# A change to a kernel

A Trainium2 kernel in raw Bass. Each change is traced through the code before it is run; then its result is given, and at the end why.

## The inputs

From the reference program:

~~~python
kernel_name = 'mk_flamingo_gated_d2_seqx_r4_0ba456'
~~~

The reference program's inputs, by name, type and shape:

~~~text
x: float32 [4, 512, 512]
ctx_512: float32 [4, 512, 128]
g_xattn: float32 [2]
g_ffn: float32 [2]
L0_xattn_Wq: float32 [128, 128]
L0_xattn_Wk: float32 [128, 128]
L0_xattn_gamma_raw: float32 []
L0_ffn_w_gate: float32 [2048, 512]
L0_ffn_w_up: float32 [2048, 512]
L0_ffn_w_down: float32 [512, 2048]
L1_xattn_Wc: float32 [512, 512]
L1_xattn_bc: float32 [512]
L1_ffn_gate_kernel: float32 [512, 8]
L1_ffn_w0_kernel: float32 [8, 512, 1024]
L1_ffn_w1_kernel: float32 [8, 512, 1024]
L1_ffn_wo_kernel: float32 [8, 1024, 512]
~~~

## The kernel

This version passes the check below. Parts that the changes do not touch are left out, as marked.

~~~python
from contextlib import ExitStack
import concourse.bass as bass
from concourse import mybir
P = 128
NB, S, D = 4, 512, 512
DC = 128
TPB = S // P
NT = NB * TPB
I = 2048
BLK = 32
TOPK = int(S * 0.3)
NH, HD = 16, 32
# ... lines 13 to 32 left out
AX = mybir.AxisListType.X
def beyond(step, n):
    return not isinstance(step, int) or step > n
def bass_flamingo(nc, x, ctx_512, g_xattn, g_ffn, Wq, Wk, gamma_raw, w_gate, w_up, w_down,
                  Wc, bc, gate_kernel, w0, w1, wo, out):
    with ExitStack() as stack:
# ... lines 39 to 42 left out
        PS = stack.enter_context(nc.psum_tensor("PS", [P, 8 * 512], F32))
        bank = [PS[:, i * 512:(i + 1) * 512] for i in range(8)]
        X = sb("X", [P, NT * D], F32)
# ... lines 46 to 56 left out
        rstd = sb("rstd", [P, NT], F32)
        nmr = sb("nmr", [P, NT], F32)
        R1 = sb("R1", [P, 16384], F32)
        R2 = sb("R2", [P, 12288], F32)
        R3 = sb("R3", [P, 8192], F32)
        wring = sb("wring", [P, 4 * CH], F32)
        x_in = sem("x_in"); c_in = sem("c_in"); w_in = sem("w_in"); par_in = sem("par_in")
        id0 = sem("id0"); id_ready = sem("id_ready"); coef_ready = sem("coef_ready")
        ln_stats = sem("ln_stats"); ln_pow = sem("ln_pow"); ln_ready = sem("ln_ready")
        ln_step = sem("ln_step"); bit_step = sem("bit_step"); cand_ready = sem("cand_ready")
        dve_counts = sem("dve_counts"); act_counts = sem("act_counts"); fin_step = sem("fin_step")
        tg_ready = sem("tg_ready")
        wt_ps = sem("wt_ps"); wt_sb = sem("wt_sb")
        ht_ps = sem("ht_ps"); ht_sb = sem("ht_sb"); qk_ps = sem("qk_ps"); qk_sb = sem("qk_sb")
        sim_ps = sem("sim_ps"); sim_sb = sem("sim_sb"); sig_sb = sem("sig_sb")
        a_ready = sem("a_ready")
        at_ps = sem("at_ps"); x1_done = sem("x1_done"); lin = sem("lin")
        stored = sem("stored")
        HT, QT, KT = ([R3[:, 1024 * k + 512 * n:1024 * k + 512 * n + 512] for n in range(2)] for k in range(3))
        WQK = R3[:, 5120:5376]
        WT = R3[:, 5376:5632]
        s1 = R3[:, 5632:5648]
        s2 = R3[:, 5648:5664]
        def ints(k):
            return R3[:, 5700 + 16 * k:5716 + 16 * k].bitcast(I32)
        key, bit, cand, flip, cbits, keep, one = (ints(k) for k in range(7))
        bits = [bit, ints(7)]
        cfloat = cbits.bitcast(F32)
        cnt = R3[:, 5700 + 16 * 8:5716 + 16 * 8]
        junk = R3[:, 0:NT * S // 2].bitcast(BF16)
        A = R2[:, 0:8192]
        SIM = R1[:, 0:8192]
        SIG = R1[:, 8192:16384]
        WGU = R2[:, 0:8192].bitcast(BF16)
        WDT = R2[:, 8192:12288].bitcast(BF16)
        wy = [R3[:, 0:UNIT], R3[:, 6144:6144 + UNIT]]
        wc = R3[:, UNIT:2 * UNIT]
        wb = R3[:, 2 * UNIT:2 * UNIT + UNIT // 2].bitcast(BF16)
        wam = R3[:, 5120:5184]
        wpow = R3[:, 5184:5248]
        wsc = [R3[:, 5248 + 64 * n:5312 + 64 * n] for n in range(2)]
        wri = [R3[:, 5376 + 64 * n:5440 + 64 * n] for n in range(2)]
        bz = R1[:, 8192:8704]
        bf8 = R1[:, 8704:8960].bitcast(F8)
        bq = R1[:, 8960:9472].bitcast(BF16)
        bzb = R1[:, 9472:9728].bitcast(BF16)
        bzt = [R1[:, 9728:9984].bitcast(BF16), R1[:, 13184:13440].bitcast(BF16)]
        bsg = R1[:, 9984:11008]
        bin_ = R1[:, 11008:12032]
        bib = R1[:, 12032:12544].bitcast(BF16)
        bit2 = R1[:, 12544:13056].bitcast(BF16)
        bam = R1[:, 13056:13088]
        bpw = R1[:, 13088:13120]
        bsc = R1[:, 13120:13152]
        bri = R1[:, 13152:13184]
        raw_first = sem("raw_first"); raw_in = sem("raw_in"); raw_up = sem("raw_up")
        raw_down = sem("raw_down"); wf_step = sem("wf_step"); wri_ready = sem("wri_ready")
        wy_ready = sem("wy_ready"); wq_step = sem("wq_step"); wb_ready = sem("wb_ready")
        wtr_ps = sem("wtr_ps"); wtr_sb = sem("wtr_sb")
        z_ready = sem("z_ready"); q_step = sem("q_step"); zb_ready = sem("zb_ready"); zt_ps = sem("zt_ps")
        zt_sb = sem("zt_sb"); gu_ps = sem("gu_ps"); silu_sb = sem("silu_sb")
        inter_ready = sem("inter_ready")
        ib_ready = sem("ib_ready"); it_ps = sem("it_ps"); it_sb = sem("it_sb"); down_ps = sem("down_ps")
        down_half = sem("down_half")
        x2_done = sem("x2_done")
        LEAD, LAG, RINGP = 24, 4, 12
        STEPS = NT * NH
        WCT = R3[:, 0:2048]
        BC = R3[:, 2048:2560]
        WCR = R3[:, 2560:4608]
        KTA = wring[:, :].bitcast(F16)
        cks = R1[:, 8192:9216].bitcast(F16)
        SX = [R1[:, 2048 * n:2048 * n + 2048] for n in range(2)]
        qs = R1[:, 4096:5120].bitcast(F16)
        QTH = [R1[:, 5120 + 1024 * n:6144 + 1024 * n].bitcast(F16) for n in range(3)]
        PT = [R2[:, 6144 + 512 * n:6656 + 512 * n] for n in range(RINGP)]
        sel = R1[:, 13440:13696].bitcast(BF16)
        mp = R1[:, 13696:13760].bitcast(BF16)
        mask = R1[:, 13760:13764]
        RM = [R1[:, 13824 + 256 * n:14080 + 256 * n].bitcast(BF16) for n in range(2)]
# ... lines 137 to 144 stand in the diff
        vo_step = sem("vo_step"); mask_set = sem("mask_set")
        cz_ready = sem("cz_ready"); qhi = sem("qhi"); qlo = sem("qlo"); qt_ps = sem("qt_ps")
        qt_sb = sem("qt_sb")
        s_ps = sem("s_ps"); max_done = sem("max_done"); mp_step = sem("mp_step"); mt_ps = sem("mt_ps")
        rm_done = sem("rm_done")
        st_ps = sem("st_ps"); exp_done = sem("exp_done"); pv_ps = sem("pv_ps"); sx_done = sem("sx_done"); sx_step = sem("sx_step")
        sum_ps = sem("sum_ps"); rs_done = sem("rs_done"); onorm = sem("onorm")
        wc_ps = sem("wc_ps"); wc_used = sem("wc_used"); xb_done = sem("xb_done"); tbc_set = sem("tbc_set")
        XS = nc.dram_tensor("slot_rows", [NSLOT * SLOT, 2 * D], F16)
        YS = nc.dram_tensor("slot_out", [NSLOT * SLOT, D], F32)
        zeros = R2[:, 8192:8192 + D].bitcast(F16)
        upper = sb("upper", [P, P], F32)
        ones = sb("ones", [P, P], F32)
        ZHL = R1[:, 0:8192].bitcast(F16)
        GK = R2[:, 0:32]
        dz = [R2[:, 512 + 512 * n:1024 + 512 * n] for n in range(2)]
        dzt = [R2[:, 1536 + 512 * n:2048 + 512 * n] for n in range(2)]
        LG = R2[:, 2560:2688]
        rt = lambda n, w=128: R2[:, 3072 + 128 * n:3072 + 128 * n + w]
        wts = sb("wts", [P, 2, NT], F32)
        posi = sb("posi", [P, 2 * NT], I32)
        slot_expert = sb("slot_expert", [P, 24], I32)
        iot = sb("iot", [P, 24 * 8], I32)
        WSL = [R2[:, 0:12288].bitcast(F16), R1[:, 0:12288].bitcast(F16)]
        ZT = [R1[:, 12288 + 1024 * n:13312 + 1024 * n].bitcast(F16) for n in range(2)]
        zin = [R1[:, 14336 + 1024 * n:15360 + 1024 * n].bitcast(F16) for n in range(2)]
        IH = R3[:, 0:1024].bitcast(F16)
        IL = R3[:, 1024:2048].bitcast(F16)
        SL = [R3[:, 2048 + 512 * n:2560 + 512 * n] for n in range(2)]
        IT = [R3[:, 3072 + 512 * n:3584 + 512 * n] for n in range(2)]
        ysb = [R3[:, 4096 + 1024 * n:5120 + 1024 * n] for n in range(2)]
        raw = ([wring[:, k * CH:(k + 1) * CH] for k in range(4)]
               + [R3[:, 6144 + k * CH:6144 + (k + 1) * CH] for k in range(2)])
        zero_set = sem("zero_set"); xs_zero = sem("xs_zero"); const_step = sem("const_step")
        wraw_in = [sem(f"wraw_in{k}") for k in range(RING)]
        cut_hi = sem("cut_hi"); cut_lo = sem("cut_lo"); gk_in = sem("gk_in")
        dz_ready = sem("dz_ready"); dhi = sem("dhi"); dlo = sem("dlo"); dzt_ps = sem("dzt_ps")
        dzt_sb = sem("dzt_sb")
        lg_ps = sem("lg_ps"); lg_sb = sem("lg_sb"); rstep = sem("rstep"); gap = sem("gap")
        gap_exp = sem("gap_exp")
        count_ps = sem("count_ps"); placed = sem("placed"); routed = sem("routed")
        scattered = sem("scattered")
        zin_in = [sem(f"zin_in{n}") for n in range(2)]
        slz_ps = sem("slz_ps"); slz_act = sem("slz_act"); slz_dve = sem("slz_dve"); h_ps = sem("h_ps")
        sl_sb = sem("sl_sb"); it32 = sem("it32"); ih_sb = sem("ih_sb"); il_sb = sem("il_sb")
        y_ps = sem("y_ps")
        d_ps = sem("d_ps")
        y_act = sem("y_act"); y_dve = sem("y_dve"); y_out = [sem(f"y_out{n}") for n in range(2)]
        gathered = [sem(f"gathered{t}") for t in range(NT)]
        half_added = sem("half_added"); x4_done = sem("x4_done")
        block = stack.enter_context(nc.Block())
        def count_from_one(engine, *sems):
            for s in sems:
                engine.sem_inc(s, 1)
        def sp_load(sp):
            sp.dma_start(C[:, :].rearrange("p (b t d) -> p b t d", b=NB, t=TPB),
                         ctx_512.rearrange("b (t p) d -> p b t d", p=P)).then_inc(c_in, 16)
            sp.dma_start(WQK.rearrange("p (w d) -> p w d", w=2)[:, 0, :], Wq).then_inc(w_in, 16)
            sp.dma_start(WQK.rearrange("p (w d) -> p w d", w=2)[:, 1, :], Wk).then_inc(w_in, 16)
            sp.dma_start(par[:, 0:2], g_xattn.partition_broadcast(P)).then_inc(par_in, 16)
            sp.dma_start(par[:, 2:4], g_ffn.partition_broadcast(P)).then_inc(par_in, 16)
            sp.dma_start(par[:, 4:5], gamma_raw.partition_broadcast(P)).then_inc(par_in, 16)
            for b in range(NB):
                sp.dma_start(X[:, b * TPB * D:(b + 1) * TPB * D].rearrange("p (t d) -> p t d", t=TPB),
                             x[b].rearrange("(t p) d -> p t d", p=P)).then_inc(x_in, 16)
        def pool_consts(pool):
            nc.gpsimd.memset(ident[:], 0.0).then_inc(id0, 1)
            nc.gpsimd.memset(mhalf[:], -0.5).then_inc(id0, 1)
            pool.wait_ge(id0, 1)
            nc.gpsimd.affine_select(out=ident[:], in_=ident[:], compare_op=ALU.not_equal, fill=1.0, base=0,
                                    pattern=[[-1, P]], channel_multiplier=1).then_inc(id0, 1)
            pool.wait_ge(id0, 3)
            nc.gpsimd.tensor_copy(ident_b[:], ident[:]).then_inc(id_ready, 1)
            nc.gpsimd.tensor_copy(ident_h[:], ident[:]).then_inc(id_ready, 1)
        def dve_moments(v, t):
            nc.vector.bn_stats(stats[:, bass.ds(t * 6, 6)], X[:, bass.ds(t * D, D)]).then_inc(ln_stats, 1)
        def ln_tiles(part):
            return slice(NT - 1, NT) if part else slice(0, NT - 1)
        def dve_ln_var(v, n, part):
            half, c, at = stats[:, :].rearrange("p (t k) -> p k t", k=6), ln_tiles(part), (2 * n + part) * 6
# ... lines 225 to 488 left out
        def dve_b_weights(v):
            n = UNIT // BLK
            def front(u, b, raw_u):
# ... lines 492 to 496 left out
                nc.vector.tensor_reduce(wam, blocks(raw_u), AX, ALU.max, apply_absolute_value=True).then_inc(wf_step, 1)
# ... lines 498 to 596 left out
        def quantize_act(v, src, n, dst, base, done):
            nb = n // BLK
            am, pw, sc, ri = bam[:, 0:nb], bpw[:, 0:nb], bsc[:, 0:nb], bri[:, 0:nb]
            nc.vector.tensor_reduce(am, blocks(src), AX, ALU.max, apply_absolute_value=True).then_inc(q_step, 1)
# ... lines 601 to 741 left out
                nc.scalar.copy(bzt[b], bank[6].bitcast(BF16)[:, 0:512]).then_inc(zt_sb, 1)
            def silu(i, half):
                h = 2 * i + half
                for n in range(2):
                    act.wait_ge(gu_ps, 4 * h + 2 * n + 1)
                    if beyond(h, 0):
                        act.wait_ge(inter_ready, 2 * h + n - 1)
                    nc.scalar.activation(bsg[:, n * 512:(n + 1) * 512], bank[n], ACT.Silu).then_inc(silu_sb, 1)
            def icopy(i, half):
                h = 2 * i + half
                act.wait_ge(it_ps, h + 1)
                if half:
                    act.wait_ge(down_half, i + 1)
                elif beyond(i, 0):
                    act.wait_ge(down_ps, i)
                nc.scalar.copy(bit2, bank[4].bitcast(BF16)).then_inc(it_sb, 1)
            def body(i, b, last=False):
                if not last:
                    norm(i + 2)
                silu(i, 1)
                icopy(i, 0)
                zcopy(i + 1, 1 - b)
                silu(i + 1, 0)
                icopy(i, 1)
            act.wait_ge(ln_ready, 2)
            norm(0)
            norm(1)
            zcopy(0, 0)
            silu(0, 0)
            body(0, 0)
            with act.Fori(0, NT // 2 - 2) as m:
                body(2 * m + 1, 1)
                body(2 * m + 2, 0)
            body(NT - 3, 1)
            body(NT - 2, 0, last=True)
            silu(NT - 1, 1)
            icopy(NT - 1, 0)
            act_projection(act)
            icopy(NT - 1, 1)
        def sp_c(sp):
            sp.wait_ge(wtr_ps, 24)
            sp.dma_start(WCR.rearrange("p (t i) -> p t i", t=4), Wc.rearrange("(t p) i -> p t i", p=P)).then_inc(wc_in, 16)
            sp.dma_start(BC, bc.partition_broadcast(P)).then_inc(wc_in, 16)
        def pool_sums(pool):
            pool.wait_ge(const_step, 4)
            pool.wait_ge(wc_in, 32)
            pool.wait_ge(tg_ready, 2)
            nc.gpsimd.tensor_scalar(TBC, BC, tg[:, 1:2], None, ALU.mult).then_inc(tbc_set, 1)
            pool.wait_ge(tbc_set, 1)
            for u in range(NT * NG):
                i, g = u // NG, u % NG
                if g == 1:
                    xt = X[:, i * D:(i + 1) * D]
                    pool.wait_ge(qhi, i * 2 + 2)
                    pool.wait_ge(cz_ready, i + 1)
                    pool.wait_ge(sx_done, u)
                    nc.gpsimd.tensor_tensor(xt, xt, TBC, ALU.add).then_inc(xb_done, 1)
                    pool.wait_ge(xb_done, i + 1)
                to = SX[i % 2][:, g * 512:(g + 1) * 512]
                for c in range(1, 4):
                    pool.wait_ge(exp_done, u * 4 + c + 1)
                    if c == 1:
                        if u:
                            pool.wait_ge(sx_done, u)
                        if g == 0 and i > 1:
                            pool.wait_ge(sum_ps, i - 1)
                        nc.gpsimd.tensor_tensor(to, PT[u * 4 % RINGP], PT[(u * 4 + 1) % RINGP], ALU.add).then_inc(sx_step, 1)
                    else:
                        pool.wait_ge(sx_step, u * 2 + c - 1)
                        nc.gpsimd.tensor_tensor(to, to, PT[(u * 4 + c) % RINGP], ALU.add).then_inc(
                            sx_step if c == 2 else sx_done, 1)
        def dve_c(v):
            dve_ln_scale(v, 2)
            nc.vector.tensor_reduce(mask, ident[:, :].rearrange("p (q j) -> p j q", j=4), AX, ALU.add).then_inc(mask_set, 1)
            v.wait_ge(ln_ready, 3)
            def low(i):
                v.wait_ge(qhi, i * 2 + 2)
                v.wait_ge(cz_ready, i + 1)
                nc.vector.tensor_tensor(parts(qs, 2), heads(cz), parts(qs, 0), ALU.subtract).then_inc(qlo, 1)
                v.wait_ge(qlo, i * 2 + 1)
# ... lines 822 to 832 stand in the diff
                v.wait_ge(mt_ps, i)
                nc.vector.tensor_scalar(part(0), m, -1.0, None, ALU.mult).then_inc(mp_step, 1)
                v.wait_ge(mp_step, i * 4 + 1)
                nc.vector.scalar_tensor_tensor(out=r, in0=m, scalar=-1.0, in1=part(0), op0=ALU.mult,
                                               op1=ALU.subtract).then_inc(mp_step, 1)
                v.wait_ge(mp_step, i * 4 + 2)
                nc.vector.tensor_copy(part(1), r).then_inc(mp_step, 1)
                v.wait_ge(mp_step, i * 4 + 3)
                nc.vector.tensor_tensor(part(2), r, part(1), ALU.subtract).then_inc(mp_step, 1)
            def spread_max(i):
                v.wait_ge(mt_ps, i + 1)
                if i > 1:
                    v.wait_ge(st_ps, (i - 1) * NH)
                nc.vector.tensor_tensor(RM[i % 2].rearrange("p (j s) -> p j s", j=4),
                                        bank[7].bitcast(BF16)[:, 0:P].unsqueeze(1).broadcast_to([P, 4, P]),
                                        mask.unsqueeze(2).broadcast_to([P, 4, P]), ALU.mult).then_inc(rm_done, 1)
            def invert(i, q):
                v.wait_ge(sum_ps, i + 1)
                v.wait_ge(onorm, i)
                nc.vector.reciprocal(rcp[:, q * P:(q + 1) * P], bank[7][:, q * P:(q + 1) * P]).then_inc(rs_done, 1)
            def normalise(i):
                v.wait_ge(rs_done, i * 4 + 4)
                v.wait_ge(pv_ps, (i + 1) * NH)
                v.wait_ge(wc_ps, i)
                nc.vector.tensor_tensor(cot, bank[5 + i % 2], rcp, ALU.mult).then_inc(onorm, 1)
            def residual(i):
                v.wait_ge(wc_ps, i + 1)
                v.wait_ge(xb_done, i + 1)
                xt = X[:, i * D:(i + 1) * D]
                nc.vector.scalar_tensor_tensor(out=xt, in0=bank[7], scalar=tg[:, 1:2], in1=xt, op0=ALU.mult,
                                               op1=ALU.add).then_inc(wc_used, 1)
                v.wait_ge(wc_used, i + 1)
                nc.vector.bn_stats(stats[:, i * 6:(i + 1) * 6], xt).then_inc(ln_stats, 1)
            v.wait_ge(wc_in, 32)
            v.wait_ge(wct_ps, 4)
            v.wait_ge(mask_set, 1)
            v.wait_ge(vo_step, 6)
            low(0)
            for n in range(8):
                peak(n)
            low(1)
            for n in range(8, NH):
                peak(n)
            split(0)
            spread_max(0)
            for n in range(NH, LEAD):
                peak(n)
            low(2)
            for i in range(NT):
                for s in range(NH):
# ... lines 883 to 900 stand in the diff
            normalise(NT - 1)
            residual(NT - 1)
        def act_c(act):
            def high(i):
                act.wait_ge(qlo, i * 2)
                act.wait_ge(qt_ps, i * 2)
                xt = X[:, i * D:(i + 1) * D]
                for n in (0, 1):
                    nc.scalar.activation(parts(qs, n), heads(xt), ACT.Identity, bias=nmr[:, i:i + 1],
                                         scale=rstd[:, i:i + 1]).then_inc(qhi, 1)
                nc.scalar.activation(cz, xt, ACT.Identity, bias=nmr[:, i:i + 1],
                                     scale=rstd[:, i:i + 1]).then_inc(cz_ready, 1)
            def qcopy(i, half):
                act.wait_ge(qt_ps, i * 2 + half + 1)
                if i > 2:
                    act.wait_ge(st_ps, (i - 2) * NH)
                nc.scalar.copy(QTH[i % 3][:, 1024 * half:1024 * half + 1024], bank[7].bitcast(F16)).then_inc(qt_sb, 1)
            def exps(k):
                act.wait_ge(st_ps, k + 1)
                if k >= RINGP:
                    act.wait_ge(pv_ps, k - RINGP + 1)
                    act.wait_ge(sx_done, (k - RINGP) // 4 + 1)
                nc.scalar.activation(PT[k % RINGP], bank[3 + k % 2], ACT.Exp, scale=QK_SCALE).then_inc(exp_done, 1)
            act.wait_ge(ln_ready, 3)
            act.wait_ge(wct_ps, 4)
            high(0)
            qcopy(0, 0)
            qcopy(0, 1)
            high(1)
            qcopy(1, 0)
            qcopy(1, 1)
            high(2)
            for i in range(NT):
                for s in range(NH):
                    exps(i * NH + s)
                    if s == 0 and i + 2 < NT:
                        qcopy(i + 2, 0)
                    if s == 2 and i + 2 < NT:
                        qcopy(i + 2, 1)
                    if s == 5 and i + 3 < NT:
                        high(i + 3)
        def pe_c(pe):
            def queries(i, half):
                pe.wait_ge(qlo, i * 2 + 2)
                for h in range(8):
                    mm = nc.tensor.transpose(bank[7].bitcast(F16)[:, h * P:(h + 1) * P],
                                             qs[:, (half * 8 + h) * P:(half * 8 + h + 1) * P], ident_h[:])
                mm.then_inc(qt_ps, 1)
            def scores(n):
                i, h = n // NH, n % NH
                pe.wait_ge(qt_sb, i * 2 + h // 8 + 1)
                if n > 2:
                    pe.wait_ge(max_done, n - 2)
                at = i // TPB * 2048 + h // 4 * 512
                nc.tensor.matmul(bank[n % 3], QTH[i % 3][:, h * P:(h + 1) * P], KTA[:, at:at + 512], start=True,
                                 stop=True).then_inc(s_ps, 1)
            def mturn(i):
                pe.wait_ge(mp_step, i * 4 + 4)
                nc.tensor.transpose(bank[7].bitcast(BF16)[:, 0:P], mp, ident_b[:]).then_inc(mt_ps, 1)
            def scores_t(k):
                i, g, c = k // NH, k % NH // 4, k % 4
                pe.wait_ge(rm_done, i + 1)
                if k > 1:
                    pe.wait_ge(exp_done, k - 1)
                to = bank[3 + k % 2]
                at = i // TPB * 2048 + g * 512 + c * P
                nc.tensor.matmul(to, sel[:, g * P:(g + 1) * P], RM[i % 2], start=True, stop=False)
                nc.tensor.matmul(to, KTA[:, at:at + P], QTH[i % 3][:, g * 512:(g + 1) * 512], start=False,
                                 stop=True).then_inc(st_ps, 1)
            def values(k):
                i, g, c = k // NH, k % NH // 4, k % 4
                pe.wait_ge(exp_done, k + 1)
                if k % NH == 0 and i > 1:
                    pe.wait_ge(onorm, i - 1)
                at = (i // TPB * TPB + c) * DC + g * HD
                for j in range(4):
                    mm = nc.tensor.matmul(bank[5 + i % 2][32 * j:32 * j + 32, g * P:(g + 1) * P], C[:, at:at + HD],
                                          PT[k % RINGP][:, j * P:(j + 1) * P], start=(c == 0), stop=(c == 3))
                mm.then_inc(pv_ps, 1)
            def sums(i):
                pe.wait_ge(sx_done, (i + 1) * NG)
                p = SX[i % 2].rearrange("p (g j s) -> p g j s", j=4, s=P)
                for j in range(4):
                    mm = nc.tensor.matmul(bank[7][32 * j:32 * j + 32, :], ones[:, 0:32], p[:, :, j, :], start=True, stop=True)
                mm.then_inc(sum_ps, 1)
            def project(i):
                pe.wait_ge(onorm, i + 1)
                for k in range(4):
                    mm = nc.tensor.matmul(bank[7], cot[:, k * P:(k + 1) * P], WCT[:, k * D:(k + 1) * D],
                                          start=(k == 0), stop=(k == 3))
                mm.then_inc(wc_ps, 1)
            queries(0, 0)
            pe.wait_ge(qt_sb, 1)
            queries(0, 1)
            pe.wait_ge(kt_sb, 2 * NB + 1)
            pe.wait_ge(wct_sb, 1)
            for n in range(NH):
                scores(n)
            pe.wait_ge(qt_sb, 2)
            queries(1, 0)
            pe.wait_ge(qt_sb, 3)
            queries(1, 1)
            pe.wait_ge(qt_sb, 4)
            mturn(0)
            for n in range(NH, LEAD):
                scores(n)
            for i in range(NT):
                for s in range(NH):
                    k = i * NH + s
                    scores_t(k)
                    if k + LEAD < STEPS:
                        scores(k + LEAD)
                    if k % 2 and k > LAG:
                        values(k - 1 - LAG)
# ... lines 1015 to 1035 stand in the diff
            sums(NT - 1)
            project(NT - 1)
        def sp_zero(sp):
            sp.wait_ge(zero_set, 1)
            sp.dma_start(XS[:, :].rearrange("(p r) n -> p r n", p=P),
                         zeros.unsqueeze(1).broadcast_to([P, NSLOT * SLOT // P, 2 * D])).then_inc(xs_zero, 16)
        def chunk_place(w, c):
            at = (c % 4) * 6 * CH + (c // 4) * 2 * CH
            return w[:, at:at + CH], w[:, at + CH:at + 2 * CH]
        def act_cut(act, s, n, c):
            act.wait_ge(wraw_in[c % RING], s * 32 + (c // RING) * 16 + 16)
            nc.scalar.activation(chunk_place(WSL[n], c)[0], raw[c % RING], ACT.Copy, scale=WSCALE).then_inc(cut_hi, 1)
        def dve_cut(v, s, n, c):
            hi, lo = chunk_place(WSL[n], c)
            v.wait_ge(cut_hi, s * NCH + c + 1)
            nc.vector.scalar_tensor_tensor(out=lo, in0=raw[c % RING], scalar=WSCALE, in1=hi, op0=ALU.mult,
                                           op1=ALU.subtract).then_inc(cut_lo, 1)
        def pool_d_consts(pool):
            nc.gpsimd.memset(ones[:], 1.0).then_inc(const_step, 1)
            nc.gpsimd.memset(upper[:], 1.0).then_inc(const_step, 1)
            pool.wait_ge(const_step, 2)
            nc.gpsimd.affine_select(out=upper[:], in_=upper[:], compare_op=ALU.is_gt, fill=0.0, base=0,
                                    pattern=[[1, P]], channel_multiplier=-1).then_inc(const_step, 1)
            nc.gpsimd.iota(iot[:, 0:128], pattern=[[0, NT], [1, NE]], base=0, channel_multiplier=0).then_inc(const_step, 1)
            pool.wait_ge(const_step, 4)
        def pool_route_tables(pool):
            pool.wait_ge(dhi, NT)
            pool.wait_ge(lg_sb, 2)
            nc.gpsimd.tensor_copy(rt(0), iot[:, 0:128]).then_inc(const_step, 1)
            pool.wait_ge(const_step, 5)
            nc.gpsimd.iota(iot[:, 0:64], pattern=[[0, NE], [SLOT, 8]], base=0, channel_multiplier=0).then_inc(const_step, 1)
            pool.wait_ge(const_step, 6)
            nc.gpsimd.tensor_copy(rt(1, 64), iot[:, 0:64]).then_inc(const_step, 1)
            pool.wait_ge(const_step, 7)
            nc.gpsimd.iota(iot[:, 0:192], pattern=[[1, 24], [0, NE]], base=0, channel_multiplier=0).then_inc(const_step, 1)
            pool.wait_ge(const_step, 8)
            nc.gpsimd.tensor_copy(rt(2, 192), iot[:, 0:192]).then_inc(const_step, 1)
        def dve_route(v):
            dve_ln_scale(v, 3)
            v.wait_ge(ln_ready, 4)
            def prep(i, b):
                if beyond(i, 1):
                    v.wait_ge(dzt_ps, i - 1)
                    v.wait_ge(dlo, i - 1)
                    v.wait_ge(dhi, i - 1)
                nc.vector.tensor_scalar(dz[b], X[:, bass.ds(i * D, D)], rstd[:, bass.ds(i, 1)], nmr[:, bass.ds(i, 1)],
                                        ALU.mult, ALU.add).then_inc(dz_ready, 1)
            def low(i, b):
                v.wait_ge(dhi, i + 1)
                v.wait_ge(dz_ready, i + 1)
                nc.vector.tensor_tensor(ZHL[:, bass.ds(i * 1024 + 512, 512)], dz[b], ZHL[:, bass.ds(i * 1024, 512)],
                                        ALU.subtract).then_inc(dlo, 1)
            def logits(i, b):
                v.wait_ge(lg_ps, i + 2)
                nc.vector.tensor_copy(LG[:, bass.ds(i * NE, NE)], bank[2 + b][:, 0:NE]).then_inc(lg_sb, 1)
            prep(0, 0)
            prep(1, 1)
            low(0, 0)
            with v.Fori(0, NT // 2 - 1) as m:
                for b in (1, 0):
                    i = 2 * m + 2 - b
                    prep(i + 1, 1 - b)
                    low(i, b)
                    logits(i - 1, 1 - b)
            low(NT - 1, 1)
            logits(NT - 2, 0)
            logits(NT - 1, 1)
            te = lambda ap: ap.rearrange("p (t e) -> p t e", e=NE)
            over_e = lambda ap: ap.unsqueeze(2).broadcast_to([P, NT, NE])
            step = [0]
            def after(ins):
                step[0] += 1
                ins.then_inc(rstep, 1)
                v.wait_ge(rstep, step[0])
            e_of, far_e, eq, pen, oh1, oh2, l2 = rt(0), rt(4), rt(5), rt(6), rt(7), rt(8), rt(9)
            m1, m2, i1 = rt(10, 16), rt(10)[:, 16:32], rt(10)[:, 32:48]
            dgap, egap, den = rt(10)[:, 48:64], rt(10)[:, 64:80], rt(10)[:, 80:96]
            both, pre, tot, inc, inc2 = rt(11), rt(12), rt(13), rt(14), rt(15)
            cmp, ns, cs, cs2, pos, pick, posf = rt(16), rt(18, 8), rt(18)[:, 8:16], rt(18)[:, 16:24], rt(19), rt(20), rt(21, 32)
            cmp3, ef = rt(22, 192), rt(24, 24)
# ... lines 1116 to 1118 left out
            for src, m, oh in ((LG, m1, oh1), (l2, m2, oh2)):
                after(nc.vector.tensor_reduce(m, te(src), AX, ALU.max))
                after(nc.vector.tensor_tensor(te(eq), te(src), over_e(m), ALU.is_equal))
                after(nc.vector.scalar_tensor_tensor(out=pen, in0=eq, scalar=-100.0, in1=far_e, op0=ALU.mult, op1=ALU.add))
                after(nc.vector.tensor_reduce(i1, te(pen), AX, ALU.min))
# ... lines 1124 to 1145 left out
            after(nc.vector.tensor_reduce(ns, c3, AX, ALU.add))
# ... lines 1147 to 1156 left out
            for k, oh in enumerate((oh1, oh2)):
                after(nc.vector.tensor_tensor(pick, pos, oh, ALU.mult))
                after(nc.vector.tensor_reduce(posf[:, k * NT:(k + 1) * NT], te(pick), AX, ALU.add))
# ... lines 1160 to 1163 left out
            after(nc.vector.tensor_reduce(ef, s3, AX, ALU.add))
# ... lines 1165 to 1537 left out
~~~

## The check

Each version is built for the chip and then run in the instruction-level simulator with its race detector on. The run must end, and the outputs must be finite and agree with the reference within bounds. A version can fail by a data race, a semaphore race, a deadlock, NaN or inf, wrong values, a read of memory that it has not written, or a refusal by the build. The simulator fills memory that was never written with NaN and refuses most reads of bytes that still belong to an earlier tile. The race detector takes semaphore waits and drains, with what follows from them, as order. Queue order serves between TensorE's matmuls and transposes, except in the row-tile case below; on another engine it does not order a compute instruction's write after an earlier compute instruction's read, whatever the distance. It also counts as data races, when nothing orders them, two engines on one PSUM bank and 32-partition quadrant, reads included; two matmuls from different row tiles of one tiling mode into one bank and quadrant; and two Pool instructions in which different Q7 cores both read or both write the same 16 partitions, the cores being counted from each operand's start partition. A wait on an engine's compute instruction covers its earlier compute instructions. Most reads of SBUF or PSUM bytes last written under another tensor's name are refused, padding included.

## Change 1, to the kernel above

~~~diff
--- before.py
+++ after.py
@@ -137,8 +137,8 @@
         cot = R1[:, 14336:14848]
         TBC = R1[:, 14848:15360]
         rcp = R1[:, 15360:15872]
-        cmx = R1[:, 15872:15888]
-        cnr = R1[:, 15888:15904]
+        cmx = R1[:, 15872:15904]
+        cnr = R1[:, 15904:15920]
         cz = WCR[:, 0:512]
         wc_in = sem("wc_in"); wct_ps = sem("wct_ps"); wct_sb = sem("wct_sb")
         khi = sem("khi"); klo = sem("klo"); kt_ps = sem("kt_ps"); kt_sb = sem("kt_sb")
@@ -822,11 +822,11 @@
                 nc.vector.tensor_copy(parts(qs, 3), parts(qs, 2)).then_inc(qlo, 1)
             def peak(n):
                 v.wait_ge(s_ps, n + 1)
-                if n % NH == 0 and n:
-                    v.wait_ge(mp_step, n // NH * 4)
-                nc.vector.tensor_reduce(cmx[:, n % NH:n % NH + 1], bank[n % 3], AX, ALU.max).then_inc(max_done, 1)
+                if n % NH == 0 and n > NH:
+                    v.wait_ge(mp_step, n // NH * 4 - 4)
+                nc.vector.tensor_reduce(cmx[:, n % 32:n % 32 + 1], bank[n % 3], AX, ALU.max).then_inc(max_done, 1)
             def split(i):
-                m = cmx.rearrange("p (g j) -> p g j", j=4)
+                m = cmx[:, i % 2 * NH:i % 2 * NH + NH].rearrange("p (g j) -> p g j", j=4)
                 r = cnr.rearrange("p (g j) -> p g j", j=4)
                 part = lambda n: mp.rearrange("p (g r) -> p g r", r=32)[:, :, 4 * n:4 * n + 4]
                 v.wait_ge(max_done, (i + 1) * NH)
@@ -883,18 +883,18 @@
                     n = i * NH + s + LEAD
                     if n < STEPS:
                         peak(n)
-                    if s in (5, 6, 8, 9) and i:
-                        invert(i - 1, (5, 6, 8, 9).index(s))
+                    if 5 <= s <= 8 and i:
+                        invert(i - 1, s - 5)
                     if s == 9 and i:
                         normalise(i - 1)
-                    if s == 7 and i + 1 < NT:
+                    if s == 9 and i + 1 < NT:
                         split(i + 1)
-                    if s == 8 and i + 3 < NT:
+                    if s == 12 and i + 3 < NT:
                         low(i + 3)
-                    if s == 12 and i:
+                    if s == 11 and i + 1 < NT:
+                        spread_max(i + 1)
+                    if s == 14 and i:
                         residual(i - 1)
-                    if s == 14 and i + 1 < NT:
-                        spread_max(i + 1)
             dve_ln_var(v, 3, 0)
             for q in range(4):
                 invert(NT - 1, q)
@@ -1015,21 +1015,25 @@
                         values(k - LAG)
                     if s == 0 and i + 2 < NT:
                         pe.wait_ge(rm_done, i + 1)
+                        if i > 1:
+                            pe.wait_ge(wc_used, i - 1)
                         queries(i + 2, 0)
                     if s == 2 and i + 2 < NT:
                         pe.wait_ge(qt_sb, 2 * i + 5)
                         queries(i + 2, 1)
-                    if s == 5 and i:
+                    if s == 4 and i:
                         if i + 2 < NT:
                             pe.wait_ge(qt_sb, 2 * i + 6)
                         sums(i - 1)
-                    if s == 10 and i:
+                    if s == 10 and i + 1 < NT:
+                        pe.wait_ge(rs_done, i * 4)
+                        if i < 2:
+                            pe.wait_ge(qt_sb, 2 * i + 6)
+                        mturn(i + 1)
+                    if s == 12 and i:
+                        if i + 1 < NT:
+                            pe.wait_ge(rm_done, i + 2)
                         project(i - 1)
-                    if s == 13 and i + 1 < NT:
-                        if i:
-                            pe.wait_ge(wc_used, i)
-                        pe.wait_ge(qt_sb, 2 * min(i + 3, NT))
-                        mturn(i + 1)
             for k in range(STEPS - LAG, STEPS):
                 values(k)
             pe.wait_ge(wc_used, NT - 1)
~~~

### Trace

1. Hunks, in order.
 - `cmx` grows to `R1[:, 15872:15904]` and `cnr` moves to 15904:15920.
 - `peak` writes column `n % 32`, with wait `mp_step >= n // NH * 4 - 4` only for `n > NH`. `split` reads half `i % 2`.
 - DVE loop: inverts at s = 5..8, `normalise` and then `split(i + 1)` at 9, `spread_max(i + 1)` at 11, `low(i + 3)` at 12, `residual(i - 1)` at 14.
 - PE loop: `queries(i + 2, 0)` gains `wc_used >= i - 1`. `sums(i - 1)` moves to s = 4. `mturn(i + 1)` moves to s = 10 with `rs_done >= 4i`. `project(i - 1)` moves to s = 12 with `rm_done >= i + 2`. The old `wc_used >= i` before `mturn` is removed. All of this shares PSUM bank 7.

2. Constants: NT = 16, NH = 16, STEPS = 256, LEAD = 24, LAG = 4.

3. Can `peak` overwrite maxima before `split` reads them? `peak(16)` writes column 16, which is fresh. `peak(32)` writes column 0 behind `mp_step >= 4`, which is all of `split(0)`. `peak(48)` waits for 8, all of `split(1)`, and runs at i=1, s=8, while `split(1)` was issued at i=0, s=9. `peak(240)` waits for 56, split(13). Each split reads 16 columns of its own half after `max_done >= (i+1)*NH`. Closed.

4. Space for the moved names: `rcp` ends at 15872, `cmx` at 15904, `cnr` at 15920, and R1 has 16384 columns. `cnr` is written by the second operation of `split` before the third reads it. A rewrite of `cnr` follows `mp_step >= i*4 + 1`, which covers the previous split's last read. `cmx` and `cnr` are DVE operands, fp32 in SBUF, as before.

5. Does the new schedule deadlock? Middle trip i=5.
 - PE s=4: `sums(4)` waits `qt_sb >= 16`. ACT gives it after `exps` at s=2, whose `scores_t` is already issued. `sx_done >= 20` needs exps through 79, also available.
 - DVE s=5..8: inverts need `sum_ps >= 5`. Meanwhile, of DVE's peaks, PE `scores` needs only peak(n-3), so PE can reach s=4 when DVE has passed s=1.
 - DVE s=9: `normalise(4)` needs `pv_ps >= 80`. PE issues values(79) at s=3. `wc_ps >= 4` comes from the previous trip. `split(6)` needs `max_done >= 112`, and peak(111) is at s=7.
 - PE s=10: `mturn(6)` needs that split. DVE's s=9 peak needs PE's s=9 scores, already issued.
 - DVE s=11: `spread_max(6)` needs `mt_ps >= 7` and the score of PE s=11. Of DVE's peaks, that score needs only the one of s=8. PE s=12 then receives `rm_done >= 7`.
 - DVE s=14: `residual(4)` needs `wc_ps >= 5` from PE s=12. PE at trip 6, s=0 wants `wc_used >= 5`, which this gives. `low(8)` at s=12 needs `high(8)`, issued by ACT at its s=5.
 No cycle appears.

6. Bank 7, trip 0: `queries(2, 0)` follows `rm_done >= 1`, so `spread_max(0)` has read. `queries(2, 1)` follows `qt_sb >= 5`. `mturn(1)` waits `qt_sb >= 6`; no sums exist, so `rs_done >= 0` is harmless.

7. Bank 7, trip 1: `queries(3, 0)` waits `rm_done >= 2`, `sums(0)` waits `qt_sb >= 8`, `mturn(2)` waits `rs_done >= 4`, which is all four inverts. `project(0)` waits `rm_done >= 3`. At trip 2, `queries(4, 0)` waits `wc_used >= 1`, so `residual(0)` has finished reading. This chain holds for every trip up to 13, where i+2 < 16.

8. Trips 14 and 15 have no `queries`, and the new `wc_used` wait sits inside `if s == 0 and i + 2 < NT`. The first bank 7 write in those trips is `sums(i - 1)` at s=4. Is it ordered after `residual(i - 2)`, which read bank 7 in the trip before?

9. Trip 14: `sums(13)` against `residual(12)`, issued by DVE at i=13, s=14. At PE i=14, s=4, k=228, `scores(252)` comes first and waits `max_done >= 250`, peak(249). DVE issues peak(249) at i=14, s=1, behind `residual(12)`. A wait on that instruction covers the earlier residual. Closed, by way of `pe.wait_ge(max_done, n - 2)`.

10. Trip 15: `sums(14)` at PE k=244 against `residual(13)`, DVE i=14, s=14. `k + LEAD < STEPS` is false from k=232 on, so no `scores` and no `max_done` wait is left. The remaining PE waits after `project(13)` (i=14, s=12) are:
 - `scores_t`: `rm_done >= 16` is `spread_max(15)`, DVE i=14, s=11, issued before `residual(13)`. `exp_done` is ACT.
 - `values(240)`: `onorm >= 14` is `normalise(13)`, DVE i=14, s=9, also earlier.
 - `sums(14)`: `sx_done >= 60`; the branch with `qt_sb` is skipped.

11. Could ACT or Pool carry the order indirectly? `exps` waits `st_ps`, `pv_ps` and `sx_done`. Pool in its loop up to u=59 waits `exp_done`, `sx_done`, `sx_step`, `sum_ps`, `qhi`, `cz_ready` and `xb_done`. The last `high(15)` depends on `qlo` up to 30, from `low(14)`. None waits `wc_used` or any DVE instruction after `residual(13)`. DVE's own later waits order DVE, not PE.

12. So `residual(13)`, reading `in0=bank[7]` over all 128 partitions, has no order with the four matmuls of `sums(14)` writing `bank[7][32 * j:32 * j + 32, :]`. The Trainium skill's PSUM page says that a TensorE write and a VectorE read in one bank and quadrant must be separated by a semaphore, since the hardware does not arbitrate. The old code had `pe.wait_ge(wc_used, i)` before `mturn(i + 1)`; at i=14 it covered `residual(13)`, and that wait is gone. The tail wait `wc_used >= NT - 1` comes only before `sums(15)`, after the loop.

13. Remaining places: `project(14)` at trip 15 waits `onorm >= 15`, and `normalise(14)` follows `rs_done >= 60`, so the inverts have read. `spread_max` rewrites `RM[i % 2]` behind `st_ps >= (i - 1) * NH`. `cot` is guarded by `wc_ps`, `rcp` by `onorm`. These close.

14. Weighing: no hang and no wrong index was found. The one fault is the missing order between `residual(13)` and `sums(14)` on bank 7. It exists in the semaphore graph on every schedule, although in time the residual would usually finish first. The race detector is expected to report it as a data race on PSUM in the last trip.

Verdict before the run: it fails with a data race (chance of passing: 4 in 100).

### Result

The version failed with a data race.

~~~text
PsumBankConflict: PSUM bank conflict (core 0): PE WRITE(PS) and the earlier DVE READ(PS) both use PSUM bank 7, partitions 0-31, and nothing orders them: the earlier instruction is DVE instruction #1614 and engine PE is only synchronized with DVE instructions through #1613.
Prior Instruction I-11458 : DVE TensorScalarPtr wait:S[xb_done]>=14 out=[dt.float32@X_set+6656:[[8192, 128], [1, 512]]] in=[dt.float32@PS_set+3584:[[4096, 128], [1, 512]], dt.float32@tg_set+1:[[8, 128], [1, 1]], dt.float32@X_set+6656:[[8192, 128], [1, 512]]] op0=AluOpType.mult reverse0=False op1=AluOpType.add reverse1=False apply_transpose=False is_tensor_scalar_addr=False is_scalar_tensor_tensor=True is_tensor_tensor_scan=False negate_second_output=False  update:S[wc_used]++1
Current Instruction I-7748 :  PE Matmult wait:S[sx_done]>=60 out=[dt.float32@PS_set+3584:[[4096, 32], [1, 512]]] in=[dt.float32@R1_set:[[16384, 128], [512, 4], [1, 128]], dt.float32@ones_set:[[128, 128], [1, 32]]] start_tensor_calc=True stop_tensor_calc=True tile_size=(128, 32) tile_position=(0, 0) 
~~~

## Trying a fix

Steps 10 to 12 found this fault. The message's DVE TensorScalarPtr #1614, waiting `xb_done` >= 14, is `residual(13)`; its PE Matmult, waiting `sx_done` >= 60, belongs to `sums(14)` on bank 7. PE must wait for `wc_used >= i - 1` in trips without `queries`.

~~~diff
--- before.py
+++ after.py
@@ -1025,4 +1025,6 @@
                         if i + 2 < NT:
                             pe.wait_ge(qt_sb, 2 * i + 6)
+                        else:
+                            pe.wait_ge(wc_used, i - 1)
                         sums(i - 1)
                     if s == 10 and i + 1 < NT:
~~~

At trip 15 the new wait asks for `wc_used >= 14`, which is `residual(13)`; at trip 14 it asks for 13. Each residual needs only the projection that PE issued at s = 12 of the trip before, plus Pool's `xb_done`, so no cycle forms. The later bank 7 uses keep `onorm >= 15`, the tail `wc_used >= 15` and `onorm >= 16`. The remaining risk is a second fault hidden after `sums(14)`, in the tail or in a left-out phase that reuses R1; the printed lines show none. Chance of passing: 94 in 100.

The patched version passed the check.

The pass confirms that the wait in the `else` branch cures the race; the patched version was not run on a chip. "PE must wait" in trips without `queries` is too wide: trip 14 was already ordered through `max_done >= 250`. "Needs only the projection" omits DVE's earlier waits, such as `mt_ps >= 16` in `spread_max(15)`. The schedule keeps its new shape, giving up only an unsafe overlap. No other printed place needs mending.

## Why change 1 failed

The deciding rule comes from the check: two engines on one PSUM bank and quadrant need order. Before the change, `pe.wait_ge(wc_used, i)` ahead of `mturn(i + 1)` gave it, waiting at i=14 for 14. On a chip, by the Trainium skill's PSUM page, overlapping access is not arbitrated and raises an error, and a matmul could overwrite the projection unread; whether the timings meet there was not run.

The trace in hindsight. The forecast was right, and by the right cause. One detail of step 10 is false: it lists "`values(240)`: `onorm >= 14`" among the PE waits before `sums(14)`. At k=243 the code issues values 238 and 239; `values(240)` comes at k=245, after `sums(14)` at k=244. The finding is unaffected, since `rm_done >= 16` is the later DVE point anyway. The message agrees with steps 10 and 11 that no indirect path closes the gap. The pass of the patched version, which adds only one wait, supports step 5 on the absence of deadlock and steps 3, 4, 6 and 7 on the order and the space of the other uses.

To carry over. When a wait that guards a shared buffer, such as a PSUM bank, is moved under a loop-bound condition such as `i + 2 < NT`, check the last trips, where both that branch and the incidental waits of the prefetched work have stopped.
